# A change to a kernel

A Trainium2 kernel in Tile. Each change is traced through the code before it is run; then its result is given, and at the end why.

## The inputs

From the reference program:

~~~python
kernel_name = 'mk_sandwich_d2_jaxref_r8_bb7b89'
~~~

The reference program's inputs, by name, type and shape:

~~~text
L0_attn_hidden_states: float32 [4, 512, 256]
L0_attn_in_proj_w: float32 [4640, 256]
L0_attn_z_bias: float32 [256]
L0_attn_conv_w: float32 [4352, 4]
L0_attn_conv_b: float32 [4352]
L0_attn_D: float32 [32]
L0_attn_out_proj_w: float32 [256, 256]
L0_attn_norm1_w: float32 [256]
L0_attn_norm2_w: float32 [256]
L0_attn_gate_w: float32 [1024, 256]
L0_attn_up_w: float32 [1024, 256]
L0_attn_down_w: float32 [256, 1024]
L0_ffn_w_router: float32 [256, 8]
L0_ffn_w_fc: float32 [8, 256, 256]
L0_ffn_w_proj: float32 [8, 256, 256]
L1_attn_in_proj_w: float32 [512, 256]
L1_attn_gate_proj_w: float32 [512, 256]
L1_attn_out_proj_w: float32 [256, 512]
L1_attn_conv_weight: float32 [512, 4]
L1_attn_conv_bias: float32 [512]
L1_attn_dt_w: float32 [8, 64]
L1_attn_dt_b: float32 [8]
L1_attn_A_log: float32 [8, 64]
L1_attn_B: float32 [8, 64]
L1_attn_C: float32 [8, 64]
L1_attn_D: float32 [8, 64]
L1_ffn_gate: float32 [8, 256]
L1_ffn_expert_bias: float32 [8]
L1_ffn_w1: float32 [8, 128, 256]
L1_ffn_w2: float32 [8, 256, 128]
L1_ffn_w3: float32 [8, 128, 256]
L1_ffn_shared_w1: float32 [128, 256]
L1_ffn_shared_w2: float32 [256, 128]
L1_ffn_shared_w3: float32 [128, 256]
~~~

## The kernel

This version passes the check below. Parts that the changes do not touch are left out, as marked.

~~~python
from contextlib import ExitStack
import concourse.bass as bass
import concourse.tile as tile
from concourse import mybir
from concourse.masks import make_identity
from concourse._compat import with_exitstack
F32 = mybir.dt.float32
BF16 = mybir.dt.bfloat16
I32 = mybir.dt.int32
AF = mybir.ActivationFunctionType
ALU = mybir.AluOpType
AX = mybir.AxisListType
PSUM = bass.MemoryType.PSUM
B, L, DM = 4, 512, 256
P = 128
NC = L // P
NH = 32
NG = 8
EPS = 1e-5
NT = 15
COLS = [
    ("norm1", 2), ("norm2", 2), ("zb", 2), ("cw", 34 * 4), ("cb", 34), ("D0", 2),
# ... lines 23 to 28 left out
NCOL = _o
# ... lines 30 to 56 left out
):
    nc = tc.nc
    V, S, G, T = nc.vector, nc.scalar, nc.gpsimd, nc.tensor
    base = ctx.enter_context(tc.tile_pool(name="base", bufs=1))
    small = ctx.enter_context(tc.tile_pool(name="small", bufs=2))
    wl = ctx.enter_context(tc.tile_pool(name="wl", bufs=1))
    shared = ctx.enter_context(tc.tile_pool(name="shared", bufs=1, space=PSUM))
    banks = [None]
    held = {"pj": 2, "dc": 2, "yA": 1, "yB": 1, "b": 2, "o": 1}
    def ps(tag, n=1):
        bufs = held[tag]
        pool = shared if tag == "dc" else banks[0]
        return pool.tile([P, n * 512], F32, tag=tag, name=f"ps_{tag}", bufs=bufs)
    xs = []
    for b in range(B):
        xt = base.tile([P, NC, DM], F32, tag=f"x{b}", name=f"x{b}")
        xs.append(xt)
    nc.sync.dma_start(out=xs[0], in_=x_in[0].rearrange("(c p) d -> p c d", p=P))
    col = base.tile([P, NCOL], F32, tag="col", name="col")
    nc.sync.dma_start(out=col, in_=cols)
    def cv(name, i=0):
        return col[:, OFF[name] + i : OFF[name] + i + 1]
    ident = base.tile([P, P], F32, tag="ident", name="ident")
    make_identity(nc, ident)
    nhalf = base.tile([P, NC], F32, tag="nhalf", name="nhalf")
    G.memset(nhalf, -0.5)
    rev = base.tile([P, 8], F32, tag="rev", name="rev")
    for i in range(8):
        G.memset(rev[:, i : i + 1], float(8 - i))
    def stats(src, s=""):
        st = small.tile([P, NC, 6], F32, tag="st" + s, name="st")
        mv = small.tile([P, NC, 2], F32, tag="mv" + s, name="mv")
        for c in range(NC):
            V.bn_stats(st[:, c, :], src[c] if isinstance(src, list) else src[:, c, :])
            V.bn_aggr(mv[:, c, :], st[:, c, :])
        return mv
    def rsqrt(src, tag):
        ve = small.tile([P, NC], F32, tag=tag + "e", name=tag + "e")
        V.tensor_scalar_add(ve, src, EPS)
        r = small.tile([P, NC], F32, tag=tag, name=tag)
        G.tensor_tensor(r, ve, nhalf, ALU.pow)
        return r
    def norm_to(dst, src, mv, r, c):
        V.tensor_scalar(dst, src, mv[:, c, 0:1], r[:, c : c + 1], ALU.subtract, ALU.mult)
    def transposed(dst, tiles, scale=None, bank="pj"):
        both = ps(bank, 2) if bank == "dc" else None
        for k in range(2):
            p = ps(bank) if both is None else both[:, k * L : (k + 1) * L]
            for c in range(NC):
                T.transpose(p[:, c * P : (c + 1) * P], tiles[c][:, k * P : (k + 1) * P], ident)
            if scale is None:
                S.copy(dst[:, k, :], p)
            else:
                S.activation(dst[:, k, :], p, AF.Copy, scale=scale(k))
    def layernorm(b, s, xn):
        mv = stats(xs[b], s)
        r = rsqrt(mv[:, :, 1], "rs" + s)
        nm = small.tile([P, NC], F32, tag="nm" + s, name="nm")
        V.scalar_tensor_tensor(nm, mv[:, :, 0], -1.0, r, ALU.mult, ALU.mult)
        for c in range(NC):
            S.activation(xn[:, c, :], xs[b][:, c, :], AF.Identity, bias=nm[:, c : c + 1], scale=r[:, c : c + 1])
    def turned(xT, xn, bank):
        transposed(xT, [xn[:, c, :] for c in range(NC)], None, bank)
    taken = [None] * B
    def add_layernorm(b, parts, s, last=False):
        mv = stats(parts, s)
        r = rsqrt(mv[:, :, 1], "rs" + s)
        off = small.tile([P, NC], F32, tag=f"off{b}", name="off")
        V.tensor_tensor(off, mv[:, :, 0], r, ALU.mult)
        if taken[b] is not None:
            V.tensor_tensor(off, off, taken[b], ALU.add)
        taken[b] = off
        if last:
            V.tensor_scalar_mul(off, off, -1.0)
        for c in range(NC):
            x = xs[b][:, c, :]
            V.scalar_tensor_tensor(x, parts[c], r[:, c : c + 1], x, ALU.mult, ALU.add)
            if last:
                S.activation(x, x, AF.Identity, bias=off[:, c : c + 1])
    def quarters(banks2):
        return [banks2[c // 2][:, (c % 2) * DM : (c % 2 + 1) * DM] for c in range(NC)]
    def conv(dst, p, w, bias):
        S.activation(dst, p, AF.Identity, bias=bias, scale=w(3))
        for s in (1, 2, 3):
            V.scalar_tensor_tensor(dst[:, s:], p[:, : L - s], w(3 - s), dst[:, s:], ALU.mult, ALU.add)
    def log1p_exp(u, e, z, bias=None):
        if bias is None:
            S.activation(e, z, AF.Abs)
        else:
            S.activation(e, z, AF.Abs, bias=bias)
        S.activation(e, e, AF.Exp, scale=-1.0)
        V.tensor_scalar_add(u, e, 1.0)
        V.scalar_tensor_tensor(e, u, -1.0, e, ALU.add, ALU.subtract)
        S.activation(u, u, AF.Ln)
        V.tensor_tensor(u, u, e, ALU.subtract)
    def top1(l, pool, tag):
        shape = [P, NC, 8]
        m = pool.tile([P, NC], F32, tag=tag + "m", name=tag + "m")
        V.tensor_reduce(m, l, AX.X, ALU.max)
        r = pool.tile(shape, F32, tag=tag + "r", name=tag + "r")
        V.tensor_tensor(r, l, m.unsqueeze(2).to_broadcast(shape), ALU.is_equal)
        V.tensor_tensor(r, r, rev.unsqueeze(1).to_broadcast(shape), ALU.mult)
        q = pool.tile([P, NC], F32, tag=tag + "q", name=tag + "q")
        V.tensor_reduce(q, r, AX.X, ALU.max)
        V.tensor_tensor(r, r, q.unsqueeze(2).to_broadcast(shape), ALU.is_equal)
        return m, r
    def top2(l, pool):
        m1, o1 = top1(l, pool, "ta")
        l2 = pool.tile([P, NC, 8], F32, tag="tl", name="tl")
        V.scalar_tensor_tensor(l2, o1, -3e38, l, ALU.mult, ALU.add)
        m2, o2 = top1(l2, pool, "tb")
        return m1, o1, m2, o2
    def router(xT, w, bank):
        p = ps(bank, 2 if bank == "dc" else 1)
        lg = p[:, : NC * 8].rearrange("p (c e) -> p c e", e=8)
        for c in range(NC):
            for k in range(2):
                T.matmul(lg[:, c, :], xT[:, k, c * P : (c + 1) * P], w[:, k, :], start=(k == 0), stop=(k == 1))
        return lg
    def by_row(wt, bank, tag):
        p = ps(bank, 2 if bank == "dc" else 1)
        for c in range(NC):
            T.transpose(p[:8, c * P : (c + 1) * P], wt[:, c, :], ident)
        wT = wk.tile([8, L], F32, tag="row", name=tag, bufs=1)
        S.copy(wT, p[:8, :L])
        d = dram.tile([8, L], F32, tag=tag, name=tag, bufs=2)
        nc.sync.dma_start(out=d, in_=wT)
        return d
    def on_all(d, e, tag, bufs):
        t = wk.tile([P, L], F32, tag=tag, name=tag, bufs=bufs)
        nc.sync.dma_start(out=t, in_=d[e : e + 1, :].to_broadcast([P, L]))
        return t
    def rows(pt):
        return pt.rearrange("p (c d) -> p c d", d=DM)
    wst = ctx.enter_context(tc.tile_pool(name="wst", bufs=1))
    dram = ctx.enter_context(tc.tile_pool(name="dram", bufs=1, space=bass.MemoryType.DRAM))
    XD = [dram.tile([L, DM], F32, tag=f"XD{i}", name=f"XD{i}") for i in range(2)]
    YS = [dram.tile([2 * L + P, DM], F32, tag=f"YS{i}", name=f"YS{i}") for i in range(2)]
    h1s = [None] * B
    def normed(b, v, vT):
        h1 = h1s[b]
        mv = stats(h1, "a")
        q = small.tile([P, NC], F32, tag="q", name="q")
        V.tensor_tensor(q, mv[:, :, 0], mv[:, :, 0], ALU.mult)
        V.tensor_tensor(q, q, mv[:, :, 1], ALU.add)
        r = rsqrt(q, "rsa")
        for c in range(NC):
            S.activation(v[:, c, :], h1[:, c, :], AF.Copy, scale=r[:, c : c + 1])
        yield 0.0, 2.6, 4.0
        transposed(vT, [v[:, c, :] for c in range(NC)], lambda k: cv("norm2", k), "dc")
        yield 1.0, 0.0, 1.8
    def feed_forward(b):
        h1 = h1s[b]
        v = wl.tile([P, NC, DM], F32, tag="v", name="v", bufs=1)
        vT = wl.tile([P, 2, L], F32, tag="vT", name="vT", bufs=1)
        yield from normed(b, v, vT)
        for half in range(2):
            hs, wds = [], []
            for f in range(half * 4, half * 4 + 4):
                we = wst.tile([P, 8, P], F32, tag="wx", name="wf", bufs=5)
                nc.sync.dma_start(out=we[:, 0:2, :], in_=w_gate[:, :, f * P : (f + 1) * P])
                nc.sync.dma_start(out=we[:, 2:4, :], in_=w_up[:, :, f * P : (f + 1) * P])
                wd = we[:, 4:6, :].rearrange("p a c -> p (a c)")
                nc.sync.dma_start(out=wd, in_=w_down[:, f, :])
                gu = ps("dc", 2)
                gp, up = gu[:, :L], gu[:, L:]
                for i, p in enumerate((gp, up)):
                    for k in range(2):
                        T.matmul(p, we[:, i * 2 + k, :], vT[:, k, :], start=(k == 0), stop=(k == 1))
                th = wl.tile([P, L], F32, tag="th", name="th", bufs=2)
                S.activation(th, gp, AF.Tanh, scale=0.5)
                V.scalar_tensor_tensor(th, th, 1.0, gp, ALU.add, ALU.mult)
                hT = wl.tile([P, L], F32, tag="hT", name="hT", bufs=5)
                V.scalar_tensor_tensor(hT, th, 0.5, up, ALU.mult, ALU.mult)
                hs.append(hT)
                wds.append(wd)
                yield 3.44, 1.5, 0.0
            for c2 in range(2):
                acc = ps("dc", 2)[:, :L]
                for i in range(2):
                    c = c2 * 2 + i
                    for f in range(4):
                        T.matmul(acc[:, i * DM : (i + 1) * DM], hs[f][:, c * P : (c + 1) * P], wds[f],
                                 start=(f == 0), stop=(f == 3))
                h = h1[:, c2 * 2 : c2 * 2 + 2, :]
                V.tensor_tensor(h, h, rows(acc), ALU.add)
                yield 3.44, 0.7, 0.0
        yield 0.0, 0.0, 0.5
        add_layernorm(b, [h1[:, c, :] for c in range(NC)], "a")
        yield 0.0, 4.5, 2.0
    def experts0(b):
        layernorm(b, "a", h1s[b])
        nc.sync.dma_start(out=XD[b % 2].rearrange("(c p) d -> p c d", p=P), in_=h1s[b])
        yield 0.0, 4.2, 2.0
        xT = wl.tile([P, 2, L], F32, tag="vT", name="xT0", bufs=1)
        turned(xT, h1s[b], "dc")
        yield 1.0, 0.0, 1.8
        lg = small.tile([P, NC, 8], F32, tag="lg", name="lg")
        V.tensor_copy(lg, router(xT, wr, "dc"))
        yield 1.8, 0.3, 0.0
        m1, o1, m2, o2 = top2(lg, small)
        hot = small.tile([P, NC, 8], BF16, tag="hot", name="hot", bufs=1)
        V.tensor_tensor(hot, o1, o2, ALU.add)
        yield 0.0, 3.4, 0.3
        p = ps("dc", 2)
        rank = p[:, 0:32].rearrange("p (c e) -> p c e", e=8)
        for c in range(NC):
# ... lines 264 to 268 left out
        full = small.tile([P, 8, 4], F32, tag="full", name="full", bufs=1)
        V.tensor_tensor(full, p[:, 32:40].unsqueeze(2).to_broadcast([P, 8, 4]),
                        steps.unsqueeze(1).to_broadcast([P, 8, 4]), ALU.is_gt)
        nt = small.tile([P, 8], F32, tag="nt", name="nt", bufs=1)
        V.tensor_reduce(nt, full, AX.X, ALU.add)
        ends = small.tile([P, 8], F32, tag="ends", name="ends", bufs=1)
        V.tensor_tensor_scan(ends, one8, nt, 0.0, ALU.mult, ALU.add)
        V.tensor_tensor(nt, ends, nt, ALU.subtract)
        pl = small.tile([P, NC, 8], F32, tag="pl", name="pl", bufs=1)
        V.scalar_tensor_tensor(pl, nt.unsqueeze(1).to_broadcast([P, NC, 8]), float(P), rank, ALU.mult, ALU.add)
        pr = small.tile([P, 2, NC, 8], F32, tag="pr", name="pr", bufs=1)
        V.tensor_tensor(pr[:, 0], o1, pl, ALU.mult)
        V.tensor_tensor(pr[:, 1], o2, pl, ALU.mult)
        at = small.tile([P, 2, NC], F32, tag="at", name="at", bufs=1)
        V.tensor_reduce(at, pr, AX.X, ALU.add)
        place = small.tile([P, 2 * NC], I32, tag="place", name="place", bufs=1)
        V.tensor_copy(place, at.rearrange("p s c -> p (s c)"))
        yield 1.0, 2.2, 0.3
        part = small.tile([P, 2, 2 * NC], I32, tag="part", name="part", bufs=1)
        V.tensor_scalar(part[:, 0], place, P - 1, None, ALU.bitwise_and)
        V.tensor_scalar(part[:, 1], place, 7, None, ALU.arith_shift_right)
        partf = small.tile([P, 2, 2 * NC], F32, tag="partf", name="partf", bufs=1)
        V.tensor_copy(partf, part)
        spot = wl.tile([P, 2 * NC, P], BF16, tag="th", name="spot", bufs=2)
        V.tensor_tensor(spot, partf[:, 0].unsqueeze(2).to_broadcast([P, 2 * NC, P]),
                        lane.unsqueeze(1).to_broadcast([P, 2 * NC, P]), ALU.is_equal)
        tl = small.tile([P, 2 * NC, NT], F32, tag="tl15", name="tl15", bufs=1)
        V.tensor_tensor(tl, partf[:, 1].unsqueeze(2).to_broadcast([P, 2 * NC, NT]),
                        lane[:, :NT].unsqueeze(1).to_broadcast([P, 2 * NC, NT]), ALU.is_equal)
        tk = small.tile([P, 2 * NC, 2, NT], BF16, tag="tk", name="tk", bufs=1)
        V.tensor_scalar(tk[:, :, 0, :], tl, mine, None, ALU.mult)
        V.tensor_tensor(tk[:, :, 1, :], tl, below.unsqueeze(2).to_broadcast([P, 2 * NC, NT]), ALU.mult)
        p = ps("dc", 2)
        for j in range(2 * NC):
            T.matmul(p[:, : 2 * NT], spot[:, j, :], tk[:, j].rearrange("p a t -> p (a t)"),
                     start=(j == 0), stop=(j == 2 * NC - 1))
        tok = small.tile([P, 2, NT], F32, tag="tok", name="tok", bufs=1)
        V.tensor_copy(tok.rearrange("p a t -> p (a t)"), p[:, : 2 * NT])
        row = small.tile([P, NT], I32, tag="dest", name="row", bufs=1)
        V.tensor_scalar(tok[:, 1], tok[:, 1], 8.0, float(P), ALU.add, ALU.mult)
        V.tensor_tensor(row, tok[:, 1], tok[:, 0], ALU.add)
        token = small.tile([P, NT], I32, tag="token", name="token", bufs=1)
        V.tensor_scalar(token, row, L - 1, None, ALU.bitwise_and)
        yield 0.6, 2.8, 0.3
        ended = small.tile([P, NT, 8], F32, tag="ended", name="ended", bufs=1)
        V.tensor_tensor(ended, lane[:, :NT].unsqueeze(2).to_broadcast([P, NT, 8]),
                        ends.unsqueeze(1).to_broadcast([P, NT, 8]), ALU.is_ge)
        ex = small.tile([P, NT], F32, tag="ex", name="ex", bufs=1)
        V.tensor_reduce(ex, ended, AX.X, ALU.add)
        V.tensor_scalar(ex, ex, 7.0, float(P), ALU.min, ALU.mult)
        wrow = small.tile([P, NT], I32, tag="wrow", name="wrow", bufs=1)
        V.tensor_scalar(wrow, ex, mine, None, ALU.add)
        V.tensor_tensor(m2, m2, m1, ALU.subtract)
        p2 = small.tile([P, NC], F32, tag="e", name="e", bufs=1)
        S.activation(p2, m2, AF.Exp)
        p1 = small.tile([P, NC], F32, tag="p1", name="p1", bufs=1)
        V.tensor_scalar_add(p1, p2, 1.0)
        V.reciprocal(p1, p1)
        V.tensor_tensor(p2, p2, p1, ALU.mult)
        x, y = XD[b % 2], YS[b % 2]
        ws, xr, hx = {}, {}, {}
        def fetch(t):
            if t < NT:
                xr[t] = wl.tile([P, DM], F32, tag="xr", name="xr", bufs=5)
                G.indirect_dma_start(out=xr[t], out_offset=None, in_=x,
                                     in_offset=bass.IndirectOffsetOnAxis(ap=token[:, t : t + 1], axis=0))
                ws[t] = wst.tile([P, 4 * DM], F32, tag="wx", name="wx", bufs=5)
                G.indirect_dma_start(out=ws[t], out_offset=None, in_=w_exp,
                                     in_offset=bass.IndirectOffsetOnAxis(ap=wrow[:, t : t + 1], axis=0))
        def three(t):
            p = ps("dc", 2)
            if t + 2 < NT:
                for k in range(2):
                    T.transpose(p[:, k * P : (k + 1) * P], xr[t + 2][:, k * P : (k + 1) * P], ident)
                hx[t + 2] = wl.tile([P, L], F32, tag="hT", name="hx", bufs=5)
                S.copy(hx[t + 2][:, : 2 * P], p[:, : 2 * P])
            if 0 <= t + 1 < NT:
                w, h = ws[t + 1], hx[t + 1]
                for d in range(2):
                    for k in range(2):
                        T.matmul(p[:, L + d * P : L + (d + 1) * P], w[:, k * DM + d * P : k * DM + (d + 1) * P],
                                 h[:, k * P : (k + 1) * P], start=(k == 0), stop=(k == 1))
                h = h[:, 2 * P :]
                S.activation(h, p[:, L : L + 2 * P], AF.Relu)
                V.tensor_tensor(h, h, h, ALU.mult)
            if t >= 0:
                w, h = ws[t], hx[t]
                for d in range(2):
                    T.matmul(p[:, 2 * P : 2 * P + DM], h[:, (2 + d) * P : (3 + d) * P],
                             w[:, (2 + d) * DM : (3 + d) * DM], start=(d == 0), stop=(d == 1))
                yr = wl.tile([P, L], F32, tag="th", name="yr", bufs=2)
                S.copy(yr[:, :DM], p[:, 2 * P : 2 * P + DM])
                G.indirect_dma_start(out=y, out_offset=bass.IndirectOffsetOnAxis(ap=row[:, t : t + 1], axis=0),
                                     in_=yr[:, :DM], in_offset=None)
        for t in range(3):
            fetch(t)
        yield 0.0, 0.0, 5.5
        for t in range(-2, NT):
            three(t)
            fetch(t + 3 if t >= 0 else NT)
            yield (0.3, 1.5, 2.4)[min(t + 2, 2)], 0.4, 0.0
        yield 0.0, 0.0, 5.0
        rsb = h1s[b]
        yg = wl.tile([P, NC, DM], F32, tag="v", name="yg", bufs=1)
        for i in range(2):
            nc.sync.dma_start(out=(rsb, yg)[i], in_=y[i * L : (i + 1) * L, :].rearrange("(c p) d -> p c d", p=P))
        yield 0.0, 0.0, 6.0
        for c in range(NC):
            S.activation(rsb[:, c, :], rsb[:, c, :], AF.Copy, scale=p1[:, c : c + 1])
            V.scalar_tensor_tensor(rsb[:, c, :], yg[:, c, :], p2[:, c : c + 1], rsb[:, c, :], ALU.mult, ALU.add)
        add_layernorm(b, [rsb[:, c, :] for c in range(NC)], "a")
        yield 0.0, 6.2, 2.5
    def layer0(b):
        yield from feed_forward(b)
        yield from experts0(b)
    with ExitStack() as c1:
        w0 = c1.enter_context(tc.tile_pool(name="w0", bufs=1))
        wk = c1.enter_context(tc.tile_pool(name="wk0", bufs=1))
        banks[0] = c1.enter_context(tc.tile_pool(name="psum0", bufs=1, space=PSUM))
        win = w0.tile([P, 2, 544], F32, tag="win", name="win")
        nc.sync.dma_start(out=win[:, :, :512], in_=w_in[:, :, :512])
        nc.sync.dma_start(out=win[:, :, 512:], in_=w_in[:, :, 4608:])
        for b in range(1, B):
            nc.scalar.dma_start(out=xs[b], in_=x_in[b].rearrange("(c p) d -> p c d", p=P))
        def load_group(g):
            t = w0.tile([P, 2, 2, 2 * P], F32, tag="wg", name="wg", bufs=2)
            for i in range(2):
                o = 512 + i * 2048 + g * 256
                nc.sync.dma_start(out=t[:, i], in_=w_in[:, :, o : o + 256])
            return t
        wgs = [load_group(0), load_group(1)]
        wo = w0.tile([P, 2, DM], F32, tag="wo", name="wo")
        nc.sync.dma_start(out=wo, in_=w_out)
        wr = base.tile([P, 2, 8], F32, tag="wr", name="wr")
        nc.sync.dma_start(out=wr, in_=w_router)
        earlier = base.tile([P, P], BF16, tag="earlier", name="earlier")
        G.memset(earlier, 1.0)
        G.affine_select(out=earlier, in_=earlier, compare_op=ALU.is_gt, fill=0.0, base=0,
                        pattern=[[1, P]], channel_multiplier=-1)
        all1 = base.tile([P, P], BF16, tag="all1", name="all1")
        G.memset(all1, 1.0)
        one8 = base.tile([P, 8], F32, tag="one8", name="one8")
        G.memset(one8, 1.0)
        count = wk.tile([P, P + 1], I32, tag="rest", name="count", bufs=1)
        G.iota(count[:, :P], pattern=[[1, P]], base=0, channel_multiplier=0)
        G.iota(count[:, P:], pattern=[[1, 1]], base=0, channel_multiplier=1)
        lane = base.tile([P, P], F32, tag="lane", name="lane")
        G.tensor_copy(lane, count[:, :P])
        mine = base.tile([P, 1], F32, tag="mine", name="mine")
        G.tensor_copy(mine, count[:, P:])
        below = base.tile([P, 8], F32, tag="below", name="below")
        G.tensor_scalar_add(below, lane[:, :8], -8.0)
        steps = base.tile([P, 4], F32, tag="steps", name="steps")
        G.tensor_scalar_mul(steps, lane[:, :4], float(P))
        tri_u = w0.tile([P, P], F32, tag="tri_u", name="tri_u")
        G.memset(tri_u, 1.0)
        G.affine_select(out=tri_u, in_=tri_u, compare_op=ALU.is_ge, fill=0.0, base=0,
                        pattern=[[1, P]], channel_multiplier=-1)
        tri_s = w0.tile([P, P], F32, tag="tri_s", name="tri_s")
        G.memset(tri_s, 1.0)
        G.affine_select(out=tri_s, in_=tri_s, compare_op=ALU.is_gt, fill=0.0, base=0,
                        pattern=[[-1, P]], channel_multiplier=1)
        ones = w0.tile([P, P], F32, tag="ones", name="ones")
        G.memset(ones, 1.0)
        bdm = w0.tile([P, 4, 8], F32, tag="bdm", name="bdm")
# ... lines 434 to 437 left out
        pen = w0.tile([P, P], F32, tag="pen", name="pen")
        G.memset(pen, 1.0)
        part = w0.tile([P, 2], F32, tag="part", name="part")
# ... lines 441 to 452 left out
        named = w0.tile([P, 16], F32, tag="named", name="named")
# ... lines 454 to 459 left out
        for k in range(2):
            z = w0.tile([P, 8, P], BF16, tag=f"St{k}", name=f"St{k}")
# ... lines 462 to 464 left out
        alP = w0.tile([P, NC, P], F32, tag="alP", name="alP")
# ... lines 466 to 472 left out
        selE = w0.tile([P, 2, P], BF16, tag="selE", name="selE")
# ... lines 474 to 482 left out
        for k in range(2):
            z = w0.tile([P, NC, 4, 4, 32], F32, tag=f"xz{k}", name=f"xz{k}")
# ... lines 485 to 487 left out
        for m in range(4):
            z = w0.tile([P, 3, 4, 32], F32, tag=f"Hz{m}", name=f"Hz{m}")
# ... lines 490 to 492 left out
        for k in range(2):
            z = w0.tile([P, 4, 4, 8, 3], F32, tag=f"eA{k}", name=f"eA{k}")
            G.memset(z, 0.0)
            eA.append(z)
        def proj(uT, w):
            p = ps("pj")
            for k in range(2):
                T.matmul(p, w[:, k, :], uT[:, k, :], start=(k == 0), stop=(k == 1))
            return p
        class Batch:
            pass
        class Side:
            def __init__(self, gens, share):
                self.gens, self.share = list(gens), share
                self.now = self.used = self.ready = 0.0
            def go(self, us, done):
                self.now += us
                self.used = max(self.used - us * self.share, -6.0)
                while self.gens and self.gens[0][0] < done and self.used <= 0.0 and self.ready <= self.now:
                    step = next(self.gens[0][1], None)
                    if step is None:
                        self.gens.pop(0)
                        continue
                    self.now += step[0]
                    self.used += step[0]
                    self.ready = self.now + (step[1] + step[2] if step[2] else 0.0)
        def second(t, k):
            for o in (0, 64):
                for i in range(3):
                    r0 = o + i * 16 + k * 8
                    for c in range(NC):
                        r = o + 48 + i * NC + c
                        nc.sync.dma_start(out=St[k][r : r + 1, :, :], in_=t.Mv[r0 : r0 + 8, c * P : (c + 1) * P])
            for c in (1, 2):
                G.tensor_copy(eA[k][:, :, :, :, c].rearrange("p m q d -> p q m d"),
                              t.ee[:, 2, c, k * 16 : (k + 1) * 16].rearrange("p (q m) -> p q m", m=4)
                              .unsqueeze(3).to_broadcast([P, 4, 4, 8]))
            p = proj(t.uT, win[:, :, 256 + k * P : 256 + (k + 1) * P])
            xcT = wk.tile([P, L], F32, tag="xcT", name="xcT", bufs=3)
            conv(xcT, p, lambda i: cv("cw", k * 4 + i), cv("cb", k))
            t.xcT.append(xcT)
            yield
            p = ps("pj")
            T.matmul(p, selE[:, k, :], t.Mv, start=True, stop=True)
            ebT = wk.tile([P, L], F32, tag="ebT", name="ebT", bufs=2)
            S.activation(ebT, p, AF.Exp)
            t.ebT.append(ebT)
            zT = wk.tile([P, L], F32, tag="zT", name="zT", bufs=2)
            S.activation(zT, proj(t.uT, win[:, :, k * P : (k + 1) * P]), AF.Silu, bias=cv("zb", k))
            t.zT.append(zT)
            yield
            p = ps("pj")
            for c in range(NC):
                T.transpose(p[:, c * P : (c + 1) * P], xcT[:, c * P : (c + 1) * P], ident)
            xd = wk.tile([P, 3, 16, 8], F32, tag="xd", name="xd", bufs=2)
            V.tensor_tensor(xd, p[:, : 3 * P].rearrange("p (c h e) -> p c h e", h=16, e=8),
                            t.ee[:, 1, 0:3, k * 16 : (k + 1) * 16].unsqueeze(3).to_broadcast([P, 3, 16, 8]), ALU.mult)
            t.xd.append(xd)
            for m in range(4):
                S.copy(xz[k][:, :, :, m, m * 8 : (m + 1) * 8].rearrange("p c q d -> p (c q) d"),
                       p.rearrange("p (a m d) -> p a m d", m=4, d=8)[:, :, m, :])
            yield
        def first(t):
            x = xs[t.b]
            h0 = h1s[t.b] = base.tile([P, NC, DM], F32, tag="h", name="h", bufs=3)
            mv = stats(x)
            r = rsqrt(mv[:, :, 1], "rs")
            q = small.tile([P, NC], F32, tag="q", name="q")
# ... lines 561 to 565 left out
            for c in range(NC):
                u = wk.tile([P, DM], F32, tag="u", name="u", bufs=4)
# ... lines 568 to 570 left out
            uT = wk.tile([P, 2, L], F32, tag="uT", name="uT", bufs=2)
# ... lines 572 to 581 left out
            dt = wk.tile([P, NC * NH], F32, tag="dt", name="dt", bufs=1)
            V.tensor_copy(dt, p[:, : NC * NH])
            yield
            l1p = wk.tile([P, NC * NH], F32, tag="l1p", name="l1p", bufs=1)
            log1p_exp(l1p, wk.tile([P, NC * NH], F32, tag="spe", name="spe", bufs=1), dt)
            al = wk.tile([P, NC, NH], F32, tag="al", name="al", bufs=1)
# ... lines 588 to 599 left out
            ee = wk.tile([P, 3, NC, NH], F32, tag="ee", name="ee", bufs=1)
# ... lines 601 to 606 left out
            rest = wk.tile([P, L], F32, tag="rest", name="rest", bufs=1)
            hi = wk.tile([P, L], BF16, tag="hi", name="hi", bufs=2)
            V.tensor_copy(hi, p)
            V.scalar_tensor_tensor(rest, hi, part[:, 0:1], p, ALU.mult, ALU.add)
            hi = wk.tile([P, L], BF16, tag="hi", name="hi2", bufs=2)
            V.tensor_copy(hi, rest)
            Mv = wk.tile([P, L], BF16, tag="Mv", name="Mv", bufs=2)
# ... lines 614 to 620 left out
        def load_pair(uT, wg, pr, pair):
            for i, tag in enumerate(("BT", "CT")):
                t = wk.tile([P, L], F32, tag=tag, name=tag, bufs=4)
# ... lines 624 to 631 left out
            pair.bt = wk.tile([P, 3, P], F32, tag="bt", name="bt", bufs=3)
            S.copy(pair.bt.rearrange("p c d -> p (c d)"), p[:, : 3 * P])
            yield
        def scores(t, k, pair, of, scs):
            df = ps("dc", 2)
# ... lines 637 to 639 left out
            sc = wk.tile([P, 2 * L], F32, tag="sc", name="sc", bufs=3)
            S.activation(sc, df, AF.Exp)
            yield
            cb = ps("dc", 2)
# ... lines 644 to 654 left out
        def states(t, k, m, pairs):
# ... lines 656 to 662 left out
            H = wk.tile([P, 4, 8, 3], F32, tag="H", name="H", bufs=2)
# ... lines 664 to 667 left out
        def batch(b):
            t = Batch()
            t.b = b
            return t
        t = batch(0)
        for _ in first(t):
# ... lines 674 to 680 left out
        side = Side([(b, layer0(b)) for b in range(B - 1)], 0.62)
        for b in range(B):
            ahead = batch(b + 1) if b + 1 < B else None
            aside = second(t, 1)
            for g, (k, m) in enumerate(order):
# ... lines 686 to 734 left out
                if g >= 3 and ahead:
                    if g == 3:
                        aside = first(ahead)
                    for _ in range(2):
                        next(aside, None)
                    side.go(2.5, b)
            h0 = h1s[b]
            side.go(1.0, b)
            for c2 in range(2):
                p = ps("pj")
                for i in range(2):
                    c = c2 * 2 + i
                    for k in range(2):
                        T.matmul(p[:, i * DM : (i + 1) * DM], t.xcT[k][:, c * P : (c + 1) * P], wo[:, k, :],
                                 start=(k == 0), stop=(k == 1))
                V.tensor_tensor(h0[:, c2 * 2 : c2 * 2 + 2, :], h0[:, c2 * 2 : c2 * 2 + 2, :], rows(p), ALU.add)
            side.go(2.0, b + 1)
            t = ahead
    w2 = ctx.enter_context(tc.tile_pool(name="w2", bufs=1))
    wk = ctx.enter_context(tc.tile_pool(name="wk2", bufs=1))
    banks[0] = ctx.enter_context(tc.tile_pool(name="psum", bufs=1, space=PSUM))
    def weight(src, tag, dt=F32):
        t = w2.tile(list(src.shape), dt, tag=tag, name=tag)
        (nc.sync if dt == F32 else nc.gpsimd).dma_start(out=t, in_=src)
        return t
    w1i = weight(w1_in, "w1i")
# ... lines 761 to 772 left out
    An = w2.tile([P, 4], F32, tag="An", name="An")
    S.activation(An, col[:, OFF["alog"] : OFF["alog"] + 4], AF.Exp)
    V.tensor_scalar_mul(An, An, -1.0)
    BC = w2.tile([P, 4], F32, tag="BC", name="BC")
    V.tensor_tensor(BC, col[:, OFF["B1"] : OFF["B1"] + 4], col[:, OFF["C1"] : OFF["C1"] + 4], ALU.mult)
    D1 = w2.tile([P, 4], F32, tag="D1", name="D1")
    V.tensor_scalar_mul(BC, BC, 0.5)
    V.tensor_scalar_mul(D1, col[:, OFF["D1"] : OFF["D1"] + 4], 0.5)
    def last_feed_forward(b):
        h1 = h1s[b]
        v = wl.tile([P, NC, DM], F32, tag="v", name="v", bufs=1)
        vT = wk.tile([P, 2, L], F32, tag="vTf", name="vT", bufs=1)
        yield from normed(b, v, vT)
        acc = ps("o", 2)
        pend = []
        for f in range(9):
            if f < 8:
                we = wk.tile([P, 6, P], F32, tag="wf", name="wf", bufs=2)
                nc.sync.dma_start(out=we[:, 0:2, :], in_=w_gate[:, :, f * P : (f + 1) * P])
                nc.sync.dma_start(out=we[:, 2:4, :], in_=w_up[:, :, f * P : (f + 1) * P])
                wd = we[:, 4:6, :].rearrange("p a c -> p (a c)")
                nc.sync.dma_start(out=wd, in_=w_down[:, f, :])
                gu = ps("dc", 2)
                gp, up = gu[:, :L], gu[:, L:]
                for i, p in enumerate((gp, up)):
                    for k in range(2):
                        T.matmul(p, we[:, i * 2 + k, :], vT[:, k, :], start=(k == 0), stop=(k == 1))
                h = wk.tile([P, L], F32, tag="hf", name="hf", bufs=3)
                S.activation(h, gp, AF.Tanh, scale=0.5)
                V.scalar_tensor_tensor(h, h, 1.0, gp, ALU.add, ALU.mult)
                V.scalar_tensor_tensor(h, h, 0.5, up, ALU.mult, ALU.mult)
                pend.append((h, wd))
            if f > 0:
                h, wd = pend.pop(0)
                for c in range(NC):
                    T.matmul(acc[:, c * DM : (c + 1) * DM], h[:, c * P : (c + 1) * P], wd,
                             start=(f == 1 and c % 2 == 0), stop=(f == 8 and c % 2 == 1), skip_group_check=True)
            yield 3.44 * (f < 8) + 1.72 * (f > 0), 1.5, 0.0
        V.tensor_tensor(h1, h1, rows(acc), ALU.add)
        add_layernorm(b, [h1[:, c, :] for c in range(NC)], "a")
        yield 0.0, 6.0, 2.0
    def mixer1_in(b, t):
        xn = wk.tile([P, NC, DM], F32, tag="xn", name="xn", bufs=2)
        layernorm(b, "m", xn)
        yield 0.0, 2.8, 4.0
        xT = wk.tile([P, 2, L], F32, tag="xTb", name="xT1", bufs=1)
        turned(xT, xn, "b")
        yield 1.0, 0.0, 1.8
        t.X = X = wk.tile([P, 4, L], F32, tag="X", name="X", bufs=2)
        for m in range(4):
            p = ps("b")
            for k in range(2):
                T.matmul(p, w1i[:, k, m * P : (m + 1) * P], xT[:, k, :], start=(k == 0), stop=(k == 1))
            conv(X[:, m, :], p, lambda t, m=m: cv("cw1", m * 4 + t), cv("cb1", m))
            S.activation(X[:, m, :], X[:, m, :], AF.Silu)
            yield 1.72, 2.3, 0.0
        t.Gt = Gt = wk.tile([P, 4, L], F32, tag="Gt", name="Gt", bufs=1)
        for m in range(4):
            p = ps("b")
            for k in range(2):
                T.matmul(p, w1g[:, k, m * P : (m + 1) * P], xT[:, k, :], start=(k == 0), stop=(k == 1))
            S.activation(Gt[:, m, :], p, AF.Tanh, scale=0.5)
            yield 1.72, 0.0, 0.0
        dp = ps("b")[:, : NC * 8].rearrange("p (c h) -> p c h", h=8)
        for c in range(NC):
            for m in range(4):
                T.matmul(dp[:, c, :], X[:, m, c * P : (c + 1) * P], dtw[:, m, :], start=(m == 0), stop=(m == 3))
        z = small.tile([P, NC, 8], F32, tag="dtz", name="dtz")
        V.tensor_tensor(z, dp, dtb.unsqueeze(1).to_broadcast([P, NC, 8]), ALU.add)
        dts = small.tile([P, NC, 8], F32, tag="dts", name="dts")
        log1p_exp(dts, small.tile([P, NC, 8], F32, tag="dte", name="dte"), z)
        V.scalar_tensor_tensor(dts, z, 0.0, dts, ALU.max, ALU.add)
        yield 3.44, 1.0, 3.6
        t.dD = by_row(dts, "b", "dD")
        yield 0.5, 0.0, 9.0
    def mixer1_out(b, t):
        X, Gt = t.X, t.Gt
        outs = ps("o", 2)
        a = wk.tile([P, 4, L], F32, tag="db", name="db", bufs=1)
# ... lines 852 to 855 left out
        for m in range(4):
            s = wk.tile([P, L], F32, tag="uu", name="uu", bufs=2)
# ... lines 858 to 866 left out
            for c in range(NC):
                T.matmul(outs[:, c * DM : (c + 1) * DM], Gt[:, m, c * P : (c + 1) * P], w1o[:, m, :],
                         start=(m == 0 and c % 2 == 0), stop=(m == 3 and c % 2 == 1), skip_group_check=True)
            yield 1.72, 0.0, 0.0
        yield 0.0, 0.0, 0.5
        add_layernorm(b, [outs[:, c * DM : (c + 1) * DM] for c in range(NC)], "o")
        yield 0.0, 4.8, 2.0
    def experts1_in(b, t):
        xn = wk.tile([P, NC, DM], F32, tag="xn", name="xn", bufs=2)
        layernorm(b, "e", xn)
        yield 0.0, 2.8, 4.0
        t.xT = xT = wk.tile([P, 2, L], F32, tag="xTe", name="xT2", bufs=2)
        turned(xT, xn, "dc")
        yield 1.0, 0.0, 1.8
        sc = small.tile([P, NC, 8], F32, tag="lg1", name="sg")
        S.activation(sc, router(xT, fg, "dc"), AF.Tanh, scale=0.5)
        V.tensor_scalar(sc, sc, 0.5, 0.5, ALU.mult, ALU.add)
        sel = small.tile([P, NC, 8], F32, tag="sel", name="sel")
        V.tensor_tensor(sel, sc, fb.unsqueeze(1).to_broadcast([P, NC, 8]), ALU.add)
        _, o1, _, o2 = top2(sel, small)
        V.tensor_tensor(o1, o1, o2, ALU.add)
        V.tensor_tensor(o1, o1, sc, ALU.mult)
        yield 1.8, 4.5, 1.0
        t.wT = by_row(o1, "dc", "wD")
        yield 0.5, 0.0, 0.0
        t.hs = wk.tile([P, L], F32, tag="hs", name="hs", bufs=1)
        gated(t.hs, sw1, sw3, xT)
        yield 3.44, 0.7, 8.0
    def gated(dst, w1, w3, rhs):
        gu = ps("dc", 2)
        gp, up = gu[:, :L], gu[:, L:]
        for p, w in ((gp, w1), (up, w3)):
            for k in range(2):
                T.matmul(p, w[:, k, :], rhs[:, k, :], start=(k == 0), stop=(k == 1))
        sg = wk.tile([P, L], F32, tag="s2b", name="sg", bufs=1)
        S.activation(sg, gp, AF.Silu)
        V.tensor_tensor(dst, sg, up, ALU.mult)
    def experts1_out(b, t):
        xT, wT, hs = t.xT, t.wT, t.hs
        he = wk.tile([P, 8, L], BF16, tag="he", name="he", bufs=1)
        xbs = {}
        def scaled(e):
            if e < 8:
                wb = on_all(wT, e, "wbb", 2)
                xbs[e] = wk.tile([P, 2, L], BF16, tag="xb", name="xb", bufs=2)
                (V if e % 3 == 0 else G).tensor_tensor(xbs[e], xT, wb.unsqueeze(1).to_broadcast([P, 2, L]), ALU.mult)
# ... lines 913 to 919 left out
        yield 0.0, 0.0, 1.5
        outs = ps("dc", 2)
        for c in range(NC):
            o = outs[:, c * DM : (c + 1) * DM]
            T.matmul(o, hs[:, c * P : (c + 1) * P], sw2, start=True, stop=False)
            for e in range(8):
                T.matmul(o, he[:, e, c * P : (c + 1) * P], fw2[:, e, :], start=False, stop=(e == 7))
        yield 5.2, 0.0, 0.5
        add_layernorm(b, [outs[:, c * DM : (c + 1) * DM] for c in range(NC)], "f", last=True)
        nc.sync.dma_start(out=out[b].rearrange("(c p) d -> p c d", p=P), in_=xs[b])
        yield 0.0, 6.0, 0.0
    class Held:
        pass
    held1 = [Held() for _ in range(B)]
    todo = dict(side.gens)
    stages = [lambda b: last_feed_forward(b) if b == B - 1 else iter(()),
              lambda b: experts0(b) if b == B - 1 else todo.get(b, iter(()))]
    stages += [lambda b, f=f: f(b, held1[b]) for f in (mixer1_in, mixer1_out, experts1_in, experts1_out)]
    N = len(stages)
    left = [[0.0] * N for _ in range(B)]
    lanes = [[0, None, 0.0] for _ in stages]
    lanes[1][2] = max(side.ready - side.now, 0.0)
    pe = dve = 0.0
    while any(l[0] < B for l in lanes):
        ready = []
        for n, (b, gen, at) in enumerate(lanes):
            if b < B and (gen or n == 0 or lanes[n - 1][0] > b):
                at = at if gen or n == 0 else max(at, left[b][n - 1])
                ready.append((at, (b + 0.1 * n if n > 1 else n - 2.0), n))
        now = [r for r in ready if r[0] <= pe] or [min(ready)]
        at, _, n = min(now, key=lambda r: r[1])
        l = lanes[n]
        if l[1] is None:
            l[1] = stages[n](l[0])
        step = next(l[1], None)
        if step is None:
            left[l[0]][n] = l[2]
            l[0], l[1] = l[0] + 1, None
            continue
        if step[0]:
            pe = max(pe, at) + step[0]
            at = pe
        if step[1]:
            dve = max(dve, at - step[0]) + step[1]
            at = max(at, dve if step[2] else dve - 4.0)
        l[2] = at + step[2]
def _arranged(i):
    import numpy as np
    def f(n):
        return np.asarray(i[n])
    def kt(w, k):
        return np.ascontiguousarray(w.reshape(k, P, -1).transpose(1, 0, 2))
    def cols(v):
        return v.reshape(-1, P).T
# ... lines 974 to 993 left out
        axis=1,
# ... lines 995 to 1027 left out
def kernel(**inputs):
# ... lines 1029 to 1035 left out
    for name, a in _arranged(inputs).items():
        a = _np.ascontiguousarray(a)
        arrays[f"in_{name}_dram"] = a
        args.append(nc.dram_tensor(f"in_{name}_dram", a.shape, _mybir.dt.from_np(a.dtype), kind="ExternalInput").ap())
    o = nc.dram_tensor("out_0_dram", (B, L, DM), _mybir.dt.float32, kind="ExternalOutput").ap()
# ... lines 1041 to 1045 left out
~~~

## The check

Each version is built for the chip and then run in the instruction-level simulator with its race detector on. The run must end, and the outputs must be finite and agree with the reference within bounds. A version can fail by a data race, a semaphore race, a deadlock, NaN or inf, wrong values, a read of memory that it has not written, or a refusal by the build. The simulator fills memory that was never written with NaN and refuses most reads of bytes that still belong to an earlier tile. Tile gives a tile its slot at its first write; tiles of one tag take their slots in the order in which the code first writes them, while other ready work may be reordered; a deadlock over slots is found when the kernel is built. The race detector takes semaphore waits and drains, with what follows from them, as order. Queue order serves between TensorE's matmuls and transposes, except in the row-tile case below; on another engine it does not order a compute instruction's write after an earlier compute instruction's read, whatever the distance. It also counts as data races, when nothing orders them, two engines on one PSUM bank and 32-partition quadrant, reads included; two matmuls from different row tiles of one tiling mode into one bank and quadrant; and two Pool instructions in which different Q7 cores both read or both write the same 16 partitions, the cores being counted from each operand's start partition. A wait on an engine's compute instruction covers its earlier compute instructions. Most reads of SBUF or PSUM bytes last written under another tensor's name are refused, padding included.

## Change 1, to the kernel above

~~~diff
--- before.py
+++ after.py
@@ -160,11 +160,11 @@
         V.tensor_reduce(q, r, AX.X, ALU.max)
         V.tensor_tensor(r, r, q.unsqueeze(2).to_broadcast(shape), ALU.is_equal)
         return m, r
-    def top2(l, pool):
-        m1, o1 = top1(l, pool, "ta")
-        l2 = pool.tile([P, NC, 8], F32, tag="tl", name="tl")
+    def top2(l, pool, s):
+        m1, o1 = top1(l, pool, "ta" + s)
+        l2 = pool.tile([P, NC, 8], F32, tag="tl" + s, name="tl")
         V.scalar_tensor_tensor(l2, o1, -3e38, l, ALU.mult, ALU.add)
-        m2, o2 = top1(l2, pool, "tb")
+        m2, o2 = top1(l2, pool, "tb" + s)
         return m1, o1, m2, o2
     def router(xT, w, bank):
         p = ps(bank, 2 if bank == "dc" else 1)
@@ -191,7 +191,7 @@
     wst = ctx.enter_context(tc.tile_pool(name="wst", bufs=1))
     dram = ctx.enter_context(tc.tile_pool(name="dram", bufs=1, space=bass.MemoryType.DRAM))
     XD = [dram.tile([L, DM], F32, tag=f"XD{i}", name=f"XD{i}") for i in range(2)]
-    YS = [dram.tile([2 * L + P, DM], F32, tag=f"YS{i}", name=f"YS{i}") for i in range(2)]
+    YS = [dram.tile([NT * P, DM], F32, tag=f"YS{i}", name=f"YS{i}") for i in range(2)]
     h1s = [None] * B
     def normed(b, v, vT):
         h1 = h1s[b]
@@ -254,7 +254,7 @@
         lg = small.tile([P, NC, 8], F32, tag="lg", name="lg")
         V.tensor_copy(lg, router(xT, wr, "dc"))
         yield 1.8, 0.3, 0.0
-        m1, o1, m2, o2 = top2(lg, small)
+        m1, o1, m2, o2 = top2(lg, small, "a")
         hot = small.tile([P, NC, 8], BF16, tag="hot", name="hot", bufs=1)
         V.tensor_tensor(hot, o1, o2, ALU.add)
         yield 0.0, 3.4, 0.3
@@ -297,18 +297,17 @@
                         lane[:, :NT].unsqueeze(1).to_broadcast([P, 2 * NC, NT]), ALU.is_equal)
         tk = small.tile([P, 2 * NC, 2, NT], BF16, tag="tk", name="tk", bufs=1)
         V.tensor_scalar(tk[:, :, 0, :], tl, mine, None, ALU.mult)
-        V.tensor_tensor(tk[:, :, 1, :], tl, below.unsqueeze(2).to_broadcast([P, 2 * NC, NT]), ALU.mult)
+        V.tensor_tensor(tk[:, :, 1, :].rearrange("p (s c) t -> p s c t", c=NC),
+                        tl.rearrange("p (s c) t -> p s c t", c=NC),
+                        lane[:, :NC].unsqueeze(1).unsqueeze(3).to_broadcast([P, 2, NC, NT]), ALU.mult)
         p = ps("dc", 2)
         for j in range(2 * NC):
             T.matmul(p[:, : 2 * NT], spot[:, j, :], tk[:, j].rearrange("p a t -> p (a t)"),
                      start=(j == 0), stop=(j == 2 * NC - 1))
         tok = small.tile([P, 2, NT], F32, tag="tok", name="tok", bufs=1)
         V.tensor_copy(tok.rearrange("p a t -> p (a t)"), p[:, : 2 * NT])
-        row = small.tile([P, NT], I32, tag="dest", name="row", bufs=1)
-        V.tensor_scalar(tok[:, 1], tok[:, 1], 8.0, float(P), ALU.add, ALU.mult)
-        V.tensor_tensor(row, tok[:, 1], tok[:, 0], ALU.add)
         token = small.tile([P, NT], I32, tag="token", name="token", bufs=1)
-        V.tensor_scalar(token, row, L - 1, None, ALU.bitwise_and)
+        V.scalar_tensor_tensor(token, tok[:, 1], float(P), tok[:, 0], ALU.mult, ALU.add)
         yield 0.6, 2.8, 0.3
         ended = small.tile([P, NT, 8], F32, tag="ended", name="ended", bufs=1)
         V.tensor_tensor(ended, lane[:, :NT].unsqueeze(2).to_broadcast([P, NT, 8]),
@@ -358,8 +357,7 @@
                              w[:, (2 + d) * DM : (3 + d) * DM], start=(d == 0), stop=(d == 1))
                 yr = wl.tile([P, L], F32, tag="th", name="yr", bufs=2)
                 S.copy(yr[:, :DM], p[:, 2 * P : 2 * P + DM])
-                G.indirect_dma_start(out=y, out_offset=bass.IndirectOffsetOnAxis(ap=row[:, t : t + 1], axis=0),
-                                     in_=yr[:, :DM], in_offset=None)
+                nc.scalar.dma_start(out=y[t * P : (t + 1) * P, :], in_=yr[:, :DM])
         for t in range(3):
             fetch(t)
         yield 0.0, 0.0, 5.5
@@ -367,12 +365,15 @@
             three(t)
             fetch(t + 3 if t >= 0 else NT)
             yield (0.3, 1.5, 2.4)[min(t + 2, 2)], 0.4, 0.0
-        yield 0.0, 0.0, 5.0
+        yield 0.0, 0.0, 10.0
         rsb = h1s[b]
         yg = wl.tile([P, NC, DM], F32, tag="v", name="yg", bufs=1)
-        for i in range(2):
-            nc.sync.dma_start(out=(rsb, yg)[i], in_=y[i * L : (i + 1) * L, :].rearrange("(c p) d -> p c d", p=P))
-        yield 0.0, 0.0, 6.0
+        for c in range(NC):
+            for i in range(2):
+                j = i * NC + c
+                G.indirect_dma_start(out=(rsb, yg)[i][:, c, :], out_offset=None, in_=y,
+                                     in_offset=bass.IndirectOffsetOnAxis(ap=place[:, j : j + 1], axis=0))
+        yield 0.0, 0.0, 11.0
         for c in range(NC):
             S.activation(rsb[:, c, :], rsb[:, c, :], AF.Copy, scale=p1[:, c : c + 1])
             V.scalar_tensor_tensor(rsb[:, c, :], yg[:, c, :], p2[:, c : c + 1], rsb[:, c, :], ALU.mult, ALU.add)
@@ -380,7 +381,8 @@
         yield 0.0, 6.2, 2.5
     def layer0(b):
         yield from feed_forward(b)
-        yield from experts0(b)
+        if b < 2:
+            yield from experts0(b)
     with ExitStack() as c1:
         w0 = c1.enter_context(tc.tile_pool(name="w0", bufs=1))
         wk = c1.enter_context(tc.tile_pool(name="wk0", bufs=1))
@@ -416,8 +418,6 @@
         G.tensor_copy(lane, count[:, :P])
         mine = base.tile([P, 1], F32, tag="mine", name="mine")
         G.tensor_copy(mine, count[:, P:])
-        below = base.tile([P, 8], F32, tag="below", name="below")
-        G.tensor_scalar_add(below, lane[:, :8], -8.0)
         steps = base.tile([P, 4], F32, tag="steps", name="steps")
         G.tensor_scalar_mul(steps, lane[:, :4], float(P))
         tri_u = w0.tile([P, P], F32, tag="tri_u", name="tri_u")
@@ -516,6 +516,10 @@
                     self.now += step[0]
                     self.used += step[0]
                     self.ready = self.now + (step[1] + step[2] if step[2] else 0.0)
+            def finish(self):
+                for _, gen in self.gens:
+                    for _ in gen:
+                        pass
         def second(t, k):
             for o in (0, 64):
                 for i in range(3):
@@ -750,6 +754,7 @@
                 V.tensor_tensor(h0[:, c2 * 2 : c2 * 2 + 2, :], h0[:, c2 * 2 : c2 * 2 + 2, :], rows(p), ALU.add)
             side.go(2.0, b + 1)
             t = ahead
+        side.finish()
     w2 = ctx.enter_context(tc.tile_pool(name="w2", bufs=1))
     wk = ctx.enter_context(tc.tile_pool(name="wk2", bufs=1))
     banks[0] = ctx.enter_context(tc.tile_pool(name="psum", bufs=1, space=PSUM))
@@ -811,6 +816,61 @@
         V.tensor_tensor(h1, h1, rows(acc), ALU.add)
         add_layernorm(b, [h1[:, c, :] for c in range(NC)], "a")
         yield 0.0, 6.0, 2.0
+    def experts0_all(b):
+        xn = h1s[b]
+        layernorm(b, "a", xn)
+        yield 0.0, 2.8, 4.0
+        xT = wl.tile([P, 2, L], F32, tag="vT", name="xT0", bufs=1)
+        turned(xT, xn, "dc")
+        yield 1.0, 0.0, 1.8
+        lg = small.tile([P, NC, 8], F32, tag="lg", name="lg")
+        V.tensor_copy(lg, router(xT, wr, "dc"))
+        yield 1.8, 0.3, 0.0
+        m1, o1, m2, o2 = top2(lg, small, "a")
+        V.tensor_tensor(m2, m2, m1, ALU.subtract)
+        p2 = small.tile([P, NC], F32, tag="e", name="e", bufs=1)
+        S.activation(p2, m2, AF.Exp)
+        p1 = small.tile([P, NC], F32, tag="p1", name="p1", bufs=1)
+        V.tensor_scalar_add(p1, p2, 1.0)
+        V.reciprocal(p1, p1)
+        V.tensor_tensor(p2, p2, p1, ALU.mult)
+        for o, p in ((o1, p1), (o2, p2)):
+            V.tensor_tensor(o, o, p.unsqueeze(2).to_broadcast([P, NC, 8]), ALU.mult)
+        V.tensor_tensor(o1, o1, o2, ALU.add)
+        yield 0.0, 5.0, 0.3
+        wT = by_row(o1, "dc", "w0D")
+        yield 0.5, 0.0, 0.0
+        for pair in range(4):
+            hs = []
+            for e in (2 * pair, 2 * pair + 1):
+                w = wst.tile([P, 4 * DM], F32, tag="wx", name="wx", bufs=5)
+                nc.sync.dma_start(out=w, in_=w_exp[e * P : (e + 1) * P, :])
+                wb = wl.tile([P, L], F32, tag="th", name="wb", bufs=2)
+                nc.sync.dma_start(out=wb, in_=wT[e : e + 1, :].to_broadcast([P, L]))
+                up = ps("dc", 2)
+                for d in range(2):
+                    p = up[:, d * L : (d + 1) * L]
+                    for k in range(2):
+                        T.matmul(p, w[:, k * DM + d * P : k * DM + (d + 1) * P], xT[:, k, :],
+                                 start=(k == 0), stop=(k == 1))
+                    h = wl.tile([P, L], F32, tag="hT", name="h0", bufs=5)
+                    S.activation(h, p, AF.Relu)
+                    V.tensor_tensor(h, h, h, ALU.mult)
+                    G.tensor_tensor(h, h, wb, ALU.mult)
+                    hs.append((h, w[:, (2 + d) * DM : (3 + d) * DM]))
+                yield 3.44, 1.5, 0.0
+            acc = ps("dc", 2)
+            for c in range(NC):
+                for i, (h, w) in enumerate(hs):
+                    T.matmul(acc[:, c * DM : (c + 1) * DM], h[:, c * P : (c + 1) * P], w, start=(i == 0), stop=(i == 3))
+            if pair == 0:
+                S.copy(xn, rows(acc))
+            else:
+                V.tensor_tensor(xn, xn, rows(acc), ALU.add)
+            yield 6.9, 1.2, 0.0
+        yield 0.0, 0.0, 1.0
+        add_layernorm(b, [xn[:, c, :] for c in range(NC)], "a")
+        yield 0.0, 4.5, 2.0
     def mixer1_in(b, t):
         xn = wk.tile([P, NC, DM], F32, tag="xn", name="xn", bufs=2)
         layernorm(b, "m", xn)
@@ -883,7 +943,7 @@
         V.tensor_scalar(sc, sc, 0.5, 0.5, ALU.mult, ALU.add)
         sel = small.tile([P, NC, 8], F32, tag="sel", name="sel")
         V.tensor_tensor(sel, sc, fb.unsqueeze(1).to_broadcast([P, NC, 8]), ALU.add)
-        _, o1, _, o2 = top2(sel, small)
+        _, o1, _, o2 = top2(sel, small, "e")
         V.tensor_tensor(o1, o1, o2, ALU.add)
         V.tensor_tensor(o1, o1, sc, ALU.mult)
         yield 1.8, 4.5, 1.0
@@ -931,21 +991,21 @@
     class Held:
         pass
     held1 = [Held() for _ in range(B)]
-    todo = dict(side.gens)
     stages = [lambda b: last_feed_forward(b) if b == B - 1 else iter(()),
-              lambda b: experts0(b) if b == B - 1 else todo.get(b, iter(()))]
+              lambda b: iter(()) if b < 2 else experts0_all(b)]
     stages += [lambda b, f=f: f(b, held1[b]) for f in (mixer1_in, mixer1_out, experts1_in, experts1_out)]
     N = len(stages)
     left = [[0.0] * N for _ in range(B)]
     lanes = [[0, None, 0.0] for _ in stages]
-    lanes[1][2] = max(side.ready - side.now, 0.0)
     pe = dve = 0.0
     while any(l[0] < B for l in lanes):
         ready = []
         for n, (b, gen, at) in enumerate(lanes):
+            if n == 3 and lanes[0][0] < B:
+                continue
             if b < B and (gen or n == 0 or lanes[n - 1][0] > b):
                 at = at if gen or n == 0 else max(at, left[b][n - 1])
-                ready.append((at, (b + 0.1 * n if n > 1 else n - 2.0), n))
+                ready.append((at, ((-2 if b == B - 1 else -1 if n < 2 else b) + 0.1 * n), n))
         now = [r for r in ready if r[0] <= pe] or [min(ready)]
         at, _, n = min(now, key=lambda r: r[1])
         l = lanes[n]
~~~

### Trace

1. Hunks in order.
 - `top2` gains a suffix `s`; the `ta`/`tl`/`tb` tags in `small` become two sets, `a` and `e`.
 - `YS` grows from [1152, 256] to [1920, 256] in DRAM.
 - `tk[:, :, 1, :]` takes the chunk number from `lane[:, :NC]`; `row` goes, and `token` comes straight from `tok`.
 - The `y` store becomes a plain `nc.scalar` DMA of tile t.
 - The final load of `y` becomes eight indirect gathers through `place`.
 - `layer0` runs `experts0` for b < 2 only; `below` is removed; `Side.finish` is added and called.
 - `experts0_all` is new: it uses tags `vT`, `wx`, `th`, `hT`, `row`, DRAM `w0D` and PSUM `dc`.
 - The stage list, the skip for n == 3 and the lane priorities change.

2. Routing arithmetic. Index j = s*4+c, and `tl` viewed as `p (s c) t` is multiplied by lane values 0..3. So the one selected source contributes its partition in `tok[:, 0]` and c in `tok[:, 1]`. The bf16 values 0..127 and 0..3 are exact. `token` = c*128 + p, which matches the `(c p)` store of XD. An unused slot sums to 0 and fetches row 0, so it is finite. All operands have three free dims, the same count as the printed `xd` product.

3. Is every row of `y` that is gathered written? Total assignments are 1024 over 8 experts, so the padded tiles number at most 15 = `NT`. `place` therefore stays below 1920. `three(t)` for t = 0, 7, 14 writes rows 0..127, 896..1023 and 1792..1919, so the whole tensor is written. Slot `place & 127` of tile `place >> 7` is row `place`, so the identity holds. Column j = i*4+c of `place` matches `at[P, 2, NC]`: i = 0 goes to `rsb` with `p1`, i = 1 to `yg` with `p2`.

4. DMA order. The Trainium skill says DMAs on a queue are not ordered by issue and that a dependent one must wait on the completion semaphore. Both the store and the gather name the tile `y`, as `XD` is already named by its store and its gather, so the tracked dependency supplies the wait. `place` has bufs=1 and is next written by the following `experts0`, traced later. `rsb` is overwritten after its XD read and the transposes, a tracked WAR.

5. `below` has no other printed reader; part of `experts0` (264 to 268) is left out and is not guessed at. `row`/`dest` has no remaining printed reader.

6. `finish` runs every remaining generator inside `c1`, with `ps("dc")` from `shared`. h1s[3] reuses the first of three `h` slots. By g = 3 of b = 2, layer0(0) has had all of b = 1; the extra idle time is 10 µs. If its tail were still untraced, it would not need anything printed in `first` beyond tracked tags, and could be reordered ahead.

7. `experts0_all` values. Softmax weights multiply the one-hots; `by_row` gives weights per expert row. `up` is two banks, one per d. After Relu and the square, `G.tensor_tensor(h, h, wb)` is all SBUF, so the ban on GpSimd in PSUM is respected. The down matmul is linear, so scaling h is equivalent. Weight slices equal those of `three`: `w[:, k*DM + d*P ...]` up, `(2+d)*DM` down, rows e*P.

8. PSUM groups. `acc` holds c = 0,1 in one bank and 2,3 in the next; each c runs i = 0..3 to the end before the next start. By the Trainium skill's PSUM rule a start clears bits, not data, so the finished half stays. `S.copy(xn, rows(acc))` fills `xn` for pair 0; later pairs add. `xn` was first read by `turned`, so nothing needed is lost.

9. Slots in a pair: 4 `hT` of 5, 2 `wx` of 5, 2 `th` of 2. In pair 1 the sixth `hT` waits for pair 0's down matmuls, already traced. `row` is bufs=1 and leaves after its DMA. The extra `top2` set costs 2*(32*4+128*3) = 1024 bytes per partition; growth is small.

10. Does the open `acc` in tag `o` (bufs=1) meet `mixer1_out`? The skip `if n == 3 and lanes[0][0] < B` prevents it. Lane 0 is then always in `ready`, so `min(ready)` is never empty. By hand: lane 0 reaches b = 3 and yields to 6.6; lane 1 skips 0 and 1 and starts b = 2 (9.4); lane 2 starts b = 0 (12.2). Lane 0 resumes at 9.4 and, with key -2, runs all nine f steps to pe near 50.7. It closes at 58.7, when mixer1_in(0) is only past its first m. So `Gt` of batch 1 is not traced before the skip ends.

11. Could mixer1_in(3), key -1.8, hang? Its `Gt` waits for mixer1_out(2), traced later, while holding `b` tiles and so holding back `row`. The printed part of mixer1_out uses `o`, `db` and `uu`, none behind those. Its hidden lines stay unjudged. No cycle shows.

12. experts1_in(3), key -1.6, now outranks experts1_out(2), key 2.5. Its `gated` takes `s2b` (bufs=1) and then writes `hs` (bufs=1), freed by the end of experts1_out(2). If traced before the last expert of out(2), `s2b` and `hs` would close a cycle. Both become ready together at T. in(3) must pass 6.8 + 2.8 + about 5.5 + 0.5, so its `gated` comes near T+15.6. out(2) fills those waits; its eight bf16 experts need roughly 10 µs, though their yields are left out. The margin seems to hold, but it is not proved.

13. Weighing: data, bounds and PSUM rules close. The riskiest new access is the gather of `y` by `place`, closed by the store `y[t * P : (t + 1) * P, :]` over all 15 tiles. The remaining risk is a slot deadlock from the new priorities in step 12. The forecast is a pass.

Verdict before the run: it passes the check (chance of passing: 70 in 100).

### Result

The version deadlocked.

~~~text
DeadlockException: Deadlock detected!
Tile hs_8961 (needed by I-8969, InstTensorTensor from kernel.py::963) is waiting for a slot of tag 'hs' (without tag= or offset=, a tile's tag is its name) of pool 'wk2' (bufs=1); all of that tag's slots are held by hs_8771.
Tile ps_dc_8982 (needed by I-8983, InstMatmult from kernel.py::960) is waiting for a slot of tag 'dc' of pool 'shared' (bufs=2); all of that tag's slots are held by ps_dc_8962, ps_dc_8970.
Tile sg_8975 (needed by I-8976, InstActivation from kernel.py::962) is waiting for a slot of tag 's2b' of pool 'wk2' (bufs=1); all of that tag's slots are held by sg_8967.
Tile xb_9065 (needed by I-9066, InstTensorTensor from kernel.py::972) is waiting for a slot of tag 'xb' (without tag= or offset=, a tile's tag is its name) of pool 'wk2' (bufs=2); all of that tag's slots are held by xb_8950, xb_8980.
Tile wbb_9079 (needed by I-9080, InstDMACopy from kernel.py::187) is waiting for a slot of tag 'wbb' (without tag= or offset=, a tile's tag is its name) of pool 'wk2' (bufs=2); all of that tag's slots are held by wbb_9063, wbb_9067.
If the tiles on a line above must be live at the same time, raise bufs= for their tag or give some of them another tag.
  line 1101, in kernel: with _tile.TileContext(nc) as tc:
~~~

## Trying a fix

Step 12 found this fault: `hs_8961` waits for `hs_8771` while `sg_8967` keeps `s2b`, so `sg_8975` of `experts1_out` cannot start. The repair must let the new `hs` be written earlier; tag `hf` has three equal slots, idle after `last_feed_forward`.

~~~diff
--- before.py
+++ after.py
@@ -950,5 +950,5 @@
         t.wT = by_row(o1, "dc", "wD")
         yield 0.5, 0.0, 0.0
-        t.hs = wk.tile([P, L], F32, tag="hs", name="hs", bufs=1)
+        t.hs = wk.tile([P, L], F32, tag="hf", name="hs", bufs=3)
         gated(t.hs, sw1, sw3, xT)
         yield 3.44, 0.7, 8.0
~~~

The product in `gated` gets a slot while the older `hs` lives, which frees `s2b` and `dc`. The skip for n == 3 puts every `hf` of `last_feed_forward` before any `experts1_in`. Tag `hs` goes, so 2048 bytes per partition are saved. The order of tracing is unchanged. The remaining risk is a hidden fault behind this one: `xTe` with two slots, or values in `experts0_all`; neither looks likely. Chance of passing: 84 in 100.

The patched version passed the check.

The run confirms that the build no longer deadlocks over `hs` and that the outputs agree; the patched version was not run on a chip. The patch cures the fault and adds no order: a later batch may still overtake, now with three slots. An earlier `hs` was not the only possible repair: an order that writes the last readers of the old `hs` first would also free the slot. The claim that `hf` is idle was read from the printed lines only; parts of `mixer1_out` and `experts1_out` are left out, among them the loop over the experts. It gives up no part of the change. `Gt` (one slot) has no such cover, and `xTe` (two slots) covers an overtaking by one batch only; the run passed with them unchanged.

## Why change 1 failed

The rule that decides the case is in the check's text: tiles of one tag are first written in the order in which the code writes them, and a deadlock over slots is found at the build. A batch written early may not need a slot whose last reader is written later and waits for something that the early batch holds until it gets that slot.

Before the change the lane key was `b + 0.1 * n` for n > 1. It gave 2.5 to `experts1_out(2)` and 3.4 to `experts1_in(3)`, so the holder of `hs` won when both were ready. The new key gives -1.6 to `experts1_in(3)` and reverses that. The message names no batch; the numbers 3 and 2 are read from these keys.

On a chip. The build stops while the instructions are being ordered, so no program exists and nothing reaches a chip.

The trace in hindsight. Step 12 named the right cycle and closed it wrongly: "Both become ready together at T" and "The margin seems to hold". Both need `experts1_in(2)` finished, but `experts1_in(3)` also waits for `mixer1_out(3)` and `experts1_out(2)` for `experts1_out(1)`, so no printed line makes them start together. The 15.6 µs is also no barrier. Each matmul step of batch 2 raises `pe`; among lanes with `r[0] <= pe` key -1.6 wins, and when there is none `[min(ready)]` takes the earliest time, so `experts1_in(3)` can go first either way. `mixer1_in(3)` and `mixer1_out(3)`, keys -1.8 and -1.7, can hold batch 2 back as well.

The old preference favoured the order that frees `hs`, though it was no guarantee.

Step 11 closed the like question for `Gt` on "No cycle shows". The message does not name `Gt`, and the patched version passed with its one slot. The pass holds for the one order these step times give, and step 11 left the hidden lines of `mixer1_out` unjudged.

To carry over. When a change lets a later batch overtake an earlier one in the order of writing, check each tag with fewer slots than there are batches that can hold one of its tiles at once. One of three things must hold: a line keeps the later batch's first write behind the earlier batch's last read, the tag has slots enough for all of them, or the remaining reads of the earlier tile that holds the slot wait for nothing that the later batch holds until it gets that slot. Estimated step times guarantee none of these.
